# A change to a kernel

A Trainium2 kernel in raw Bass. Each change is traced through the code before it is run; then its result is given, and at the end why.

## The inputs

From the reference program:

~~~python
kernel_name = 'mk_xattn_seq_d2_seqx_r4_7daf2f'
~~~

The reference program's inputs, by name, type and shape:

~~~text
x: float32 [8, 256, 512]
ctx_2048: float32 [8, 256, 512]
mask_1x1xSxS2_fc1: float32 [1, 1, 256, 256]
mask_Bx1xSxS2_ff1: float32 [8, 1, 256, 256]
mask_Bx1x2048_bf1: bool [8, 1, 512]
L0_xattn_ln1_s: float32 [512]
L0_xattn_ln1_b: float32 [512]
L0_xattn_w_qkv: float32 [512, 1536]
L0_xattn_b_qkv: float32 [1536]
L0_xattn_w_ao: float32 [512, 512]
L0_xattn_b_ao: float32 [512]
L0_xattn_ln2_s: float32 [512]
L0_xattn_ln2_b: float32 [512]
L0_xattn_w_q: float32 [512, 512]
L0_xattn_b_q: float32 [512]
L0_xattn_w_kv: float32 [512, 1024]
L0_xattn_b_kv: float32 [1024]
L0_xattn_w_co: float32 [512, 512]
L0_xattn_b_co: float32 [512]
L0_xattn_ln3_s: float32 [512]
L0_xattn_ln3_b: float32 [512]
L0_xattn_w1: float32 [512, 2048]
L0_xattn_b1: float32 [2048]
L0_xattn_w2: float32 [2048, 512]
L0_xattn_b2: float32 [512]
L1_xattn_Wq: float32 [256, 256]
L1_xattn_bq: float32 [256]
L1_xattn_Wk: float32 [256, 256]
L1_xattn_bk: float32 [256]
L1_xattn_Wv: float32 [256, 256]
L1_xattn_bv: float32 [256]
~~~

## The kernel

This version passes the check below. Parts that the changes do not touch are left out, as marked.

~~~python
import concourse.bass as bass
from concourse import mybir
from contextlib import ExitStack
F32 = mybir.dt.float32
F32R = mybir.dt.float32r
U8 = mybir.dt.uint8
ALU = mybir.AluOpType
ACT = mybir.ActivationFunctionType
AX = mybir.AxisListType
P = 128
B, S, H = 8, 256, 512
NT = S // P
KT = H // P
NH, HD = 16, 32
HPG = P // HD
F = 4 * H
EPS = 1e-5
DMA = 16
def counted_to(engine, value):
    return value if isinstance(value, int) else engine.to_reg(value)
def attention_phase(nc, name, cross, x_in, x_out, context, mask, w_qkv, w_out, bias_qk, bias_v,
                    bias_o, ln_s, ln_b):
    NQK = 8
# ... lines 24 to 30 stand in the diff
        def sb(n, shape, dtype=F32):
            return ctx.enter_context(nc.sbuf_tensor(f"{name}_{n}", shape, dtype))
        def pb(n, shape):
            return ctx.enter_context(nc.psum_tensor(f"{name}_{n}", shape, F32))
# ... lines 35 to 37 left out
        w_hi = sb("w_hi", [P, KT, 3 * H], F32R)
        w_lo = sb("w_lo", [P, KT, 3 * H], F32R)
        wo_hi = sb("wo_hi", [P, KT, H], F32R)
        wo_lo = sb("wo_lo", [P, KT, H], F32R)
        bqk = sb("bqk", [P, NQK])
        bv_row = sb("bv_row", [P, H])
        bo_row = sb("bo_row", [P, H])
        lns = sb("lns", [P, KT])
        lnb = sb("lnb", [P, KT])
        ident = sb("ident", [P, P])
        neg_half = sb("neg_half", [P, NT])
        x_ln = sb("x_ln", [P, NT, H])
        x_res = sb("x_res", [P, NT, H])
# ... lines 51 to 57 stand in the diff
            c_nat = sb("c_nat", [P, NT, H])
            c_hi = sb("c_hi", [P, KT, S], F32R)
            c_lo = sb("c_lo", [P, KT, S], F32R)
        qk_hi = sb("qk_hi", [P, NQK, S], F32R)
# ... lines 62 to 68 stand in the diff
        NS = 4
        sc = sb("sc", [P, NS, 2, NT, S])
        neg_max = sb("neg_max", [P, NS, 2, NT])
        sums = sb("sums", [P, 2, NT, HPG])
        recip = sb("recip", [P, 2, NT, HPG])
        recip_b = sb("recip_b", [P, NT, HPG, HD])
        probs_t = sb("probs_t", [P, 2, HPG, NT, S])
        recip_t = sb("recip_t", [P, S])
# ... lines 77 to 82 stand in the diff
        ps_t = pb("ps_t", [P, 2, NT, S])
        ps_r = pb("ps_r", [P, 2 * S])
        ps_c = pb("ps_c", [P, 2 * S])
        ps_p = pb("ps_p", [P, 2, H])
        ps_p4 = ps_p[:, :, :].rearrange("p b (k s) -> p (b k) s", k=2)
# ... lines 88 to 92 left out
        c_loaded, c_turned = sem("c_loaded"), sem("c_turned")
        c_copied, c_hi_made, c_lo_made = sem("c_copied"), sem("c_hi_made"), sem("c_lo_made")
# ... lines 95 to 97 left out
        z_made, turned, y_made = sem("z_made"), sem("turned"), sem("y_made")
        y_hi_made, y_lo_made = sem("y_hi_made"), sem("y_lo_made")
        qk_summed, qk_hi_made, qk_lo_made = sem("qk_summed"), sem("qk_hi_made"), sem("qk_lo_made")
# ... lines 101 to 106 left out
        pv_summed, cx_made = sem("pv_summed"), sem("cx_made")
        cx_hi_made, cx_lo_made = sem("cx_hi_made"), sem("cx_lo_made")
        o_summed, res_biased, x_made = sem("o_summed"), sem("res_biased"), sem("x_made")
        WCHUNKS = 4
        NCONST = 5
        with nc.Block() as block:
            @block.sync
            def _(sp):
# ... lines 115 to 117 left out
                def load_c(b):
                    sp.dma_start(c_nat[:, :, :], context[b].rearrange("(j p) d -> p j d", p=P)
                                 ).then_inc(c_loaded, DMA)
# ... lines 121 to 126 left out
                def store(b):
                    sp.wait_ge(x_made, NT * b + NT)
                    sp.dma_start(x_out[b].rearrange("(j p) d -> p j d", p=P), x_res[:, :, :]
                                 ).then_inc(stored, DMA)
                def stack(half, b, first=False):
                    n_qk_lo_made = counted_to(sp, NQK * b + 4 * half + 4)
                    n_scored = counted_to(sp, PAIRS * (b - 1) + 4 * half + 4)
                    sp.wait_ge(ident_made, 1)
                    sp.wait_ge(qk_lo_made, n_qk_lo_made)
                    if not first:
                        sp.wait_ge(scored, n_scored)
                    for kind in range(2):
# ... lines 139 to 141 left out
                        for r, src in enumerate(blocks):
                            for i in range(HPG):
                                sp.dma_start(
                                    dst[HD * r:HD * r + HD, 8 * half + i:8 * half + 8:HPG, :].bitcast(F32),
                                    src[HD * i:HD * i + HD, n:n + 2, :].bitcast(F32)
                                ).then_inc(stacked[half], DMA)
                def weights(c):
                    if c >= 2:
                        sp.wait_ge(w_lo_made, c - 1)
                    src = w_qkv[:, c * H:c * H + H] if c < 3 else w_out
# ... lines 152 to 159 left out
                sp.dma_start(bv_row[:, :], bias_v.broadcast_to([P, H])).then_inc(consts_loaded, DMA)
                sp.dma_start(bo_row[:, :], bias_o.broadcast_to([P, H])).then_inc(consts_loaded, DMA)
                load_mask(0)
                if cross:
# ... lines 164 to 170 stand in the diff
                load_res(0)
                if cross:
                    sp.wait_ge(c_turned, 2)
                    load_c(1)
                    sp.wait_ge(mask_made, 1)
# ... lines 176 to 192 stand in the diff
                            load_mask(b + 2)
                step(0, first=True)
                with sp.Fori(1, B - 2) as b:
                    step(b)
                step(B - 2, more=False)
# ... lines 198 to 201 left out
            def _(pool):
# ... lines 203 to 208 left out
                def make_rstd(b):
# ... lines 210 to 213 left out
                    if not isinstance(b, int) or b > 0:
                        pool.wait_ge(z_made, n_z_made)
                    nc.gpsimd.tensor_scalar(rstd[:, :], mean_var[:, :, 1], 1.0, EPS, ALU.mult, ALU.add
# ... lines 217 to 220 left out
                def round_y(b, first=False):
                    n_y_made = counted_to(pool, KT * b + KT)
                    n_v_summed = counted_to(pool, NT * b)
                    pool.wait_ge(ident_made, 1)
                    pool.wait_ge(y_made, n_y_made)
                    if not first:
                        pool.wait_ge(v_summed, n_v_summed)
                    nc.gpsimd.tensor_scalar(y_hi[:, :, :], y[:, :, :], 1.0, 0.0, ALU.mult, ALU.add
                                            ).then_inc(y_hi_made, 1)
                def round_c(b, first=False):
# ... lines 231 to 236 left out
                    nc.gpsimd.tensor_scalar(c_hi[:, :, :], y[:, :, :], 1.0, 0.0, ALU.mult, ALU.add
                                            ).then_inc(c_hi_made, 1)
                def bias_res(b):
                    pool.wait_ge(res_loaded, DMA * b + DMA)
                    nc.gpsimd.tensor_tensor(x_res[:, :, :], x_res[:, :, :],
                                            bo_row[:, :].unsqueeze(1).to_broadcast([P, NT, H]),
                                            ALU.add).then_inc(res_biased, 1)
                def round_cx(b, first=False):
                    n_cx_made = counted_to(pool, GROUPS * b + GROUPS)
                    n_o_summed = counted_to(pool, NT * b)
                    pool.wait_ge(ident_made, 1)
                    pool.wait_ge(cx_made, n_cx_made)
                    if not first:
                        pool.wait_ge(o_summed, n_o_summed)
                    nc.gpsimd.tensor_scalar(cx_hi[:, :, :], cx[:, :, :], 1.0, 0.0, ALU.mult, ALU.add
                                            ).then_inc(cx_hi_made, 1)
                make_rstd(0)
                round_y(0, True)
                if cross:
                    round_c(0, True)
                make_rstd(1)
# ... lines 258 to 273 stand in the diff
                    step(b)
                step(B - 2, more=False)
                step(B - 1, last=True, more=False)
                round_cx(B - 1)
            @block.scalar
            def _(act):
                def round_w(c):
# ... lines 281 to 295 stand in the diff
                def copy_c(b):
                    act.wait_ge(y_lo_made, b + 1)
                    for i in range(2):
                        act.wait_ge(c_turned, 2 * b + i + 1)
                        nc.scalar.activation(y[:, 2 * i:2 * i + 2, :], ps_p4[:, 2 * i:2 * i + 2, :],
                                             ACT.Copy).then_inc(c_copied, 1)
                def round_qk(b, c, first=False):
                    kind, tiles = CHUNKS[c]
                    for i, t in enumerate(tiles):
                        n = 2 * c + i
                        act.wait_ge(qk_summed, NQK * b + n + 1)
                        if i == 0 and c % 2 == 0 and not first:
                            act.wait_ge(stacked[c // 2], STACK_DMAS * DMA * b)
                        col = 4 * kind + t
                        nc.scalar.activation(qk_hi[:, n, :], ps_p[:, i, 0:S], ACT.Identity,
                                             bias=bqk[:, col:col + 1]).then_inc(qk_hi_made, 1)
                def exps(b, u, first=False):
                    if u % 2 == 0 and not (first and u < 4):
                        act.wait_ge(recip_made, GROUPS * b + u // 2 - 1)
                    for i in range(4):
                        h, t = i // 2, i % 2
                        act.wait_ge(masked, 4 * (PAIRS * b + u) + i + 1)
# ... lines 318 to 322 left out
                def copy_probs(b, u, first=False):
                    g = u // 2
                    if u % 2 == 0 and not (first and g < 2):
                        act.wait_ge(pv_summed, GROUPS * b + g - 1)
                    act.wait_ge(probs_turned, 2 * (PAIRS * b + u) + 2)
                    nc.scalar.activation(probs_t[:, g % 2, 2 * (u % 2):2 * (u % 2) + 2, :, :],
                                         ps_t[:, :, :, :], ACT.Copy).then_inc(probs_made, 1)
                def copy_recip(b, g):
                    act.wait_ge(recip_turned, GROUPS * b + g + 1)
                    if not (isinstance(b, int) and b == 0 and g == 0):
                        act.wait_ge(cx_made, GROUPS * b + g)
                    nc.scalar.activation(recip_t[:, :], ps_r[:, 0:S], ACT.Copy).then_inc(recip_copied, 1)
# ... lines 335 to 341 stand in the diff
                    round_qk(0, c, True)
# ... lines 343 to 369 stand in the diff
                    dve.wait_ge(w_hi_made, c + 1)
                    hi = w_hi[:, :, c * H:c * H + H] if c < 3 else wo_hi[:, :, :]
                    lo = w_lo[:, :, c * H:c * H + H] if c < 3 else wo_lo[:, :, :]
                    nc.vector.tensor_tensor(lo, stage[c % 2], hi.bitcast(F32), ALU.subtract
                                            ).then_inc(w_lo_made, 1)
                def norm_stats(b):
                    dve.wait_ge(x_loaded, DMA * b + DMA)
                    for j in range(NT):
                        nc.vector.bn_stats(stats[:, j, :], x_ln[:, j, :]).then_inc(stats_made, 1)
# ... lines 379 to 383 left out
                def normalise(b):
                    dve.wait_ge(rstd_made, b + 1)
                    for j in range(NT):
                        nc.vector.tensor_scalar(x_ln[:, j, :], x_ln[:, j, :], mean_var[:, j, 0:1],
                                                rstd[:, j:j + 1], ALU.subtract, ALU.mult
                                                ).then_inc(z_made, 1)
                def split_y(b):
                    dve.wait_ge(y_hi_made, b + 1)
                    nc.vector.tensor_tensor(y_lo[:, :, :], y[:, :, :], y_hi[:, :, :].bitcast(F32),
                                            ALU.subtract).then_inc(y_lo_made, 1)
                def split_c(b):
                    dve.wait_ge(c_hi_made, b + 1)
                    nc.vector.tensor_tensor(c_lo[:, :, :], y[:, :, :], c_hi[:, :, :].bitcast(F32),
                                            ALU.subtract).then_inc(c_lo_made, 1)
                def split_qk(b, c):
                    kind, tiles = CHUNKS[c]
                    for i, t in enumerate(tiles):
                        n = 2 * c + i
                        dve.wait_ge(qk_hi_made, NQK * b + n + 1)
                        col = 4 * kind + t
                        nc.vector.scalar_tensor_tensor(
# ... lines 405 to 416 stand in the diff
                    if not (isinstance(b, int) and b == 0):
                        dve.wait_ge(masked, 4 * PAIRS * b)
                    nc.vector.tensor_scalar(mask_mul[:, :, :], mask_raw[:, :, :], HD ** -0.5, None,
                                            ALU.mult).then_inc(mask_mul_made, 1)
                    nc.vector.tensor_scalar(mask_add[:, :, :], mask_raw[:, :, :], 10000.0, -10000.0,
                                            ALU.mult, ALU.add).then_inc(mask_made, 1)
                def mask_scores(b, u, first=False):
                    if u == 0 and (first or cross):
                        dve.wait_ge(mask_made, b + 1)
                    dve.wait_ge(scored, PAIRS * b + u + 1)
                    if not (first and u < NS):
                        dve.wait_ge(probs_turned, 2 * (PAIRS * b + u - NS + 1))
# ... lines 429 to 434 left out
                    n_multiplied = counted_to(dve, PAIRS * b + u + 1)
                    dve.wait_ge(ident_made, 1)
                    dve.wait_ge(multiplied, n_multiplied)
                    for i in range(4):
                        h, t = i // 2, i % 2
                        nc.vector.tensor_tensor_reduce(
                            out=sc[:, s, h, t, :], in0=sc[:, s, h, t, :], in1=mask_add[:, t, :],
                            scale=-1.0, scalar=3e38, op0=ALU.add, op1=ALU.min,
                            accum_out=neg_max[:, s, h, t:t + 1]).then_inc(masked, 1)
                def recips(b, g):
                    dve.wait_ge(exped, 4 * (PAIRS * b + 2 * g + 2))
                    nc.vector.reciprocal(recip[:, g % 2, :, :], sums[:, g % 2, :, :]).then_inc(recip_made, 1)
                    dve.wait_ge(recip_made, GROUPS * b + g + 1)
                    if not (isinstance(b, int) and b == 0 and g == 0):
                        dve.wait_ge(recip_turned, GROUPS * b + g)
                    nc.vector.tensor_copy(recip_b[:, :, :, :].rearrange("p t h d -> p (t h) d"),
                                          recip[:, g % 2, :, :].rearrange("p t h -> p (t h)")
                                          .unsqueeze(2).to_broadcast([P, NT * HPG, HD])
                                          ).then_inc(recip_spread, 1)
                def scale_cx(b, g, first=False):
                    if g == 0 and not first:
                        dve.wait_ge(cx_lo_made, b)
                    dve.wait_ge(pv_summed, GROUPS * b + g + 1)
                    dve.wait_ge(recip_copied, GROUPS * b + g + 1)
                    nc.vector.tensor_tensor(cx[:, g, :], ps_c[:, 0:S], recip_t[:, :], ALU.mult
                                            ).then_inc(cx_made, 1)
                def split_cx(b):
                    dve.wait_ge(cx_hi_made, b + 1)
                    nc.vector.tensor_tensor(cx_lo[:, :, :], cx[:, :, :], cx_hi[:, :, :].bitcast(F32),
                                            ALU.subtract).then_inc(cx_lo_made, 1)
                def add_res(b):
                    dve.wait_ge(res_biased, b + 1)
                    for j in range(NT):
                        dve.wait_ge(o_summed, NT * b + j + 1)
                        nc.vector.tensor_tensor(x_res[:, j, :], ps_p[:, j, :], x_res[:, j, :], ALU.add
                                                ).then_inc(x_made, 1)
# ... lines 471 to 474 left out
                split_y(0)
                if cross:
                    split_c(0)
# ... lines 478 to 521 stand in the diff
                add_res(B - 1)
            @block.tensor
            def _(pe):
                def passes(out, lhs, rhs, l_slice, r_slice, steps, done):
# ... lines 526 to 539 left out
                def turn_x(b, first=False):
                    if first:
                        pe.wait_ge(ident_made, 3)
                    else:
# ... lines 544 to 564 stand in the diff
                        if c > 0:
                            pe.wait_ge(qk_lo_made, NQK * b + 2 * c - 1 + i)
                        col = (4 * kind + t) * P
                        passes(ps_p[:, i, 0:S], (w_hi, w_lo), src, lambda w, k: w[:, k, col:col + P],
                               lambda a, k: a[:, k, :], KT, qk_summed)
                def project_v(b):
                    src = (c_hi, c_lo) if cross else (y_hi, y_lo)
                    for j in range(NT):
                        pe.wait_ge(qk_lo_made, NQK * b + NQK - 1 + j)
                        passes(ps_p[:, j, :], src, (w_hi, w_lo), lambda a, k: a[:, k, j * P:j * P + P],
                               lambda w, k: w[:, k, 2 * H:3 * H], KT, v_summed)
                def project_o(b):
                    pe.wait_ge(cx_lo_made, b + 1)
                    for j in range(NT):
                        passes(ps_p[:, j, :], (cx_hi, cx_lo), (wo_hi, wo_lo),
                               lambda a, k: a[:, k, j * P:j * P + P], lambda w, k: w[:, k, :],
                               KT, o_summed)
                def scores(b, u, first=False):
                    if u % 4 == 0:
                        pe.wait_ge(stacked[u // 4], STACK_DMAS * DMA * (b + 1))
                    if not (first and u == 0):
                        pe.wait_ge(multiplied, PAIRS * b + u)
                    for h in range(2):
                        for t in range(NT):
                            ins = nc.tensor.matmul(ps_s[:, h, t, :],
                                                   q_stack[0:3 * HD, 2 * u + h, t * P:t * P + P],
                                                   k_stack[0:3 * HD, 2 * u + h, :], start=True, stop=True)
                    ins.then_inc(scored, 1)
                def turn_probs(b, u, first=False):
                    pe.wait_ge(exped, 4 * (PAIRS * b + u) + 4)
                    if not (first and u == 0):
                        pe.wait_ge(probs_made, PAIRS * b + u)
                    for h in range(2):
                        for k in range(NT):
                            for t in range(NT):
                                ins = nc.tensor.transpose(ps_t[:, h, k, t * P:t * P + P],
# ... lines 601 to 607 stand in the diff
                    for t in range(NT):
                        ins = nc.tensor.transpose(ps_r[:, t * P:t * P + P],
                                                  recip_b[:, t, :, :].rearrange("p h d -> p (h d)"),
                                                  ident[:, :])
                    ins.then_inc(recip_turned, 1)
                    pe.wait_ge(probs_made, PAIRS * b + 2 * g + 2)
                    if g == 0:
                        pe.wait_ge(v_made, NT * b + NT)
                    if not (first and g == 0):
                        pe.wait_ge(cx_made, GROUPS * b + g)
                    for k in range(NT):
# ... lines 619 to 625 stand in the diff
                if cross:
                    turn_c(0)
                pe.wait_ge(w_lo_made, WCHUNKS)
# ... lines 629 to 665 stand in the diff
        nc.all_engine_barrier()
def mlp_phase(nc, x_in, x_out, w1, w2, b1, b2, ln_s, ln_b):
    name = "mlp"
    MT = F // P
# ... lines 670 to 673 left out
    with ExitStack() as ctx:
        sems = []
        def sb(n, shape, dtype=F32):
            return ctx.enter_context(nc.sbuf_tensor(f"{name}_{n}", shape, dtype))
# ... lines 678 to 682 left out
        w1_hi = sb("w1_hi", [P, KT, F], F32R)
        w1_lo = sb("w1_lo", [P, KT, F], F32R)
        w2_hi = sb("w2_hi", [P, MT, H], F32R)
        w2_lo = sb("w2_lo", [P, MT, H], F32R)
        stage = sb("stage", [P, 2, KT, H])
        b1_col = sb("b1_col", [P, MT])
        b2_row = sb("b2_row", [P, H])
        lns = sb("lns", [P, KT])
        lnb = sb("lnb", [P, KT])
        ident = sb("ident", [P, P])
        neg_half = sb("neg_half", [P, NT])
        x_ln = sb("x_ln", [P, NT, H])
        x_res = sb("x_res", [P, NT, H])
# ... lines 696 to 713 left out
        z_made, turned, y_made = sem("z_made"), sem("turned"), sem("y_made")
        y_hi_made, y_lo_made = sem("y_hi_made"), sem("y_lo_made")
        h_summed, g_made = sem("h_summed"), sem("g_made")
        g_hi_made, g_lo_made = sem("g_hi_made"), sem("g_lo_made")
        o_added, res_biased, x_made = sem("o_added"), sem("res_biased"), sem("x_made")
# ... lines 719 to 721 left out
        with nc.Block() as block:
            @block.sync
            def _(sp):
# ... lines 725 to 730 left out
                def store(b):
                    sp.wait_ge(x_made, NT * b + NT)
# ... lines 733 to 735 left out
                for c in range(WCHUNKS):
# ... lines 737 to 741 left out
                    if c == 1:
# ... lines 743 to 745 left out
                        sp.dma_start(b2_row[:, :], b2.broadcast_to([P, H])).then_inc(consts_loaded, DMA)
                load_res(0)
                sp.wait_ge(turned, 2)
                load_x(1)
                def step(b, first=False, last=False):
                    if not first:
                        store(b - 1)
                        sp.wait_ge(stored, DMA * b)
                        load_res(b)
                    if not last:
                        sp.wait_ge(turned, 2 * (b + 2))
                        load_x(b + 2)
# ... lines 758 to 765 left out
            def _(pool):
# ... lines 767 to 784 left out
                def round_y(b, par, early=False):
# ... lines 786 to 788 left out
                    pool.wait_ge(y_made, n_y_made)
# ... lines 790 to 793 left out
                def round_g(b, m, first=False):
# ... lines 795 to 800 left out
                    nc.gpsimd.tensor_scalar(g_hi[:, m % RING, :, :], g[:, m % 2, :, :], 1.0, 0.0,
                                            ALU.mult, ALU.add).then_inc(g_hi_made, 1)
                make_rstd(0, True)
                round_y(0, 0, True)
                def step(b, par, first=False, last=False):
                    for m in range(M):
                        round_g(b, m, first)
                        if m == 2:
# ... lines 809 to 811 left out
                            nc.gpsimd.tensor_tensor(x_res[:, :, :], x_res[:, :, :],
                                                    b2_row[:, :].unsqueeze(1).to_broadcast([P, NT, H]),
                                                    ALU.add).then_inc(res_biased, 1)
# ... lines 815 to 824 left out
            def _(act):
# ... lines 826 to 829 left out
                def scale_y(b, first=False):
                    for k in range(KT):
                        if k % 2 == 0:
                            act.wait_ge(turned, 2 * b + k // 2 + 1)
                        if k == 0 and not first:
                            act.wait_ge(y_lo_made, b)
                        nc.scalar.activation(y[:, k, :], ps_x[:, k, :], ACT.Identity,
                                             bias=lnb[:, k:k + 1], scale=lns[:, k:k + 1]
                                             ).then_inc(y_made, 1)
# ... lines 839 to 850 left out
                def step(b, first=False, last=False):
                    for m in range(M):
                        gelus(b, m, first)
                        if first and m < 4:
                            round_w(4 + m)
                        if m == 5 and not last:
                            scale_y(b + 1)
# ... lines 858 to 862 left out
            def _(dve):
# ... lines 864 to 868 left out
                def norm_stats(b):
                    dve.wait_ge(x_loaded, DMA * b + DMA)
                    for j in range(NT):
                        nc.vector.bn_stats(stats[:, j, :], x_ln[:, j, :]).then_inc(stats_made, 1)
# ... lines 873 to 883 left out
                def split_y(b, par):
                    dve.wait_ge(y_hi_made, b + 1)
                    nc.vector.tensor_tensor(y_lo[:, par, :, :], y[:, :, :],
                                            y_hi[:, par, :, :].bitcast(F32), ALU.subtract
                                            ).then_inc(y_lo_made, 1)
# ... lines 889 to 893 left out
                def add_res(b, par):
                    dve.wait_ge(res_biased, b + 1)
                    dve.wait_ge(o_added, M * b + M)
                    for j in range(NT):
                        nc.vector.tensor_tensor(x_res[:, j, :], ps_o[:, par, j, :], x_res[:, j, :],
                                                ALU.add).then_inc(x_made, 1)
# ... lines 900 to 924 left out
            def _(pe):
                def turn_x(b):
                    pe.wait_ge(z_made, NT * b + NT)
                    for i in range(2):
# ... lines 929 to 932 left out
                        ins.then_inc(turned, 1)
                def hidden(b, m, par, first=False):
                    if m == 0:
                        pe.wait_ge(y_lo_made, b + 1)
# ... lines 937 to 948 left out
                def output(b, m, par, first=False):
                    pe.wait_ge(g_lo_made, M * b + m + 1)
                    if m == 0 and not first:
                        pe.wait_ge(x_made, NT * (b - 1))
# ... lines 953 to 965 left out
                def step(b, par, first=False, second=False, last=False):
                    for m in range(M):
                        hidden(b, m, par, first)
                        if m >= LAG:
                            if first and m % 2 == 0:
                                pe.wait_ge(w_lo_made, 4 + m // 2)
                            output(b, m - LAG, par, first or second)
                        elif not first:
                            output(b - 1, m + M - LAG, 1 - par)
                        if m == 4 and not last:
                            pe.wait_ge(y_made, KT * b + KT)
                            turn_x(b + 1)
# ... lines 978 to 989 left out
def style_phase(nc, x_in, context, keep, out, wq, wk, wv, b_stack, minus_lo, bv):
    name = "style"
    C, T = S, H
    CT = C // P
# ... lines 994 to 998 left out
    GROUPS = NH // 4
# ... lines 1000 to 1016 left out
    def index(s, t):
        return sum(4 + len(e) for e in EXTRAS[:s]) + t
# ... lines 1019 to 1025 left out
    def extra_turns(s, before=False, tail=0):
# ... lines 1027 to 1029 left out
    with ExitStack() as ctx:
        sems = []
        def sb(n, shape, dtype=F32):
            return ctx.enter_context(nc.sbuf_tensor(f"{name}_{n}", shape, dtype))
# ... lines 1034 to 1046 left out
        bv_row = sb("bv_row", [P, C])
# ... lines 1048 to 1072 left out
        second = sb("second", [P, 2, CT, T])
# ... lines 1074 to 1113 left out
        with nc.Block() as block:
            @block.sync
            def _(sp):
# ... lines 1117 to 1141 left out
                sp.dma_start(bv_row[:, :], bv.broadcast_to([P, C])).then_inc(consts_loaded, DMA)
# ... lines 1143 to 1167 left out
            def _(pool):
# ... lines 1169 to 1180 left out
                def round_xc(b, first=False):
# ... lines 1182 to 1187 left out
                    for i in range(2):
                        nc.gpsimd.tensor_scalar(xc_hi[:, i, :, :], xc[:, i, :, :], 1.0, 0.0,
                                                ALU.mult, ALU.add).then_inc(xc_hi_made, 1)
# ... lines 1191 to 1354 left out
            def _(dve):
# ... lines 1356 to 1365 left out
                def stack(b, s, t, kind, j, first=False):
                    order = [("qk".index(k), jj) for ss in (*range(3, NH), *range(3))
                             for k, jj in EXTRAS[ss] if k in ("q", "k")]
                    n = 2 * NB * (b + (1 if s >= 3 else 0)) + order.index((kind, j)) + 1
                    dve.wait_ge(neg_hi_made, n)
                    if not first:
                        done = 8 * HG * (b if s >= 3 else b - 1) + 16 * (j // 2 + 1)
                        dve.wait_ge(rescored, done)
                    nc.vector.scalar_tensor_tensor(
                        out=(q_stack, k_stack)[kind][:, j, :], in0=ps_a[:, bank(s, t), :],
                        scalar=bias[:, kind, j:j + 1], in1=neg_hi[:, kind, :].bitcast(F32),
                        op0=ALU.add, op1=ALU.add).then_inc(turn_read, 1)
                def bias_v_rows(b, par, s, t, i, first=False):
                    if i == 0 and not first:
                        dve.wait_ge(weighed, HG * b)
                    dve.wait_ge(turn_filled, turn(b, s, t) + 1)
                    nc.vector.tensor_tensor(
                        vv[:, 1 - par, 2 * i:2 * i + 2, :, 0:D],
                        ps_a[:, bank(s, t), :].rearrange("p (t h d) -> p t h d", t=2, d=D),
                        bv_row[:, :].rearrange("p (h d) -> p h d", d=D).unsqueeze(1)
                        .to_broadcast([P, 2, NH, D]), ALU.add).then_inc(v_made, 1)
                    dve.wait_ge(v_made, 2 * (b + 1) + i + 1)
                    dve.sem_inc(turn_read, 1)
# ... lines 1389 to 1498 left out
                nc.vector.tensor_reduce(minus_odd[:, :], ident[0:2 * HT, 1:2 * HT:2], axis=AX.X,
                                        op=ALU.add, negate=True).then_inc(odd_made, 1)
# ... lines 1501 to 1751 left out
~~~

## The check

Each version is built for the chip and then run in the instruction-level simulator with its race detector on. The run must end, and the outputs must be finite and agree with the reference within bounds. A version can fail by a data race, a semaphore race, a deadlock, NaN or inf, wrong values, a read of memory that it has not written, or a refusal by the build. The simulator fills memory that was never written with NaN and refuses most reads of bytes that still belong to an earlier tile.

## Change 1, to the kernel above

~~~diff
--- before.py
+++ after.py
@@ -24,7 +24,7 @@
     PAIRS = NH // 2
     GROUPS = NH // HPG
     STACK_DMAS = 2 * 3 * HPG
-    QK_SLOTS = (3, 4, 5, 6)
+    QK_SLOTS = (3, 4, 6, 7)
     CHUNKS = [(0, (0, 1)), (1, (0, 1)), (0, (2, 3)), (1, (2, 3))]
     with ExitStack() as ctx:
         sems = []
@@ -51,7 +51,6 @@
         stats = sb("stats", [P, NT, 6])
         mean_var = sb("mean_var", [P, NT, 2])
         rstd = sb("rstd", [P, NT])
-        y = sb("y", [P, KT, S])
         y_hi = sb("y_hi", [P, KT, S], F32R)
         y_lo = sb("y_lo", [P, KT, S], F32R)
         if cross:
@@ -62,7 +61,7 @@
         qk_lo = sb("qk_lo", [P, NQK, S], F32R)
         q_stack = sb("q_stack", [P, NH, S], F32R)
         k_stack = sb("k_stack", [P, NH, S], F32R)
-        v = sb("v", [P, NT, H])
+        v = sb("v", [P, 2, NT, H])
         mask_raw = sb("mask_raw", [P, NT, S])
         mask_mul = sb("mask_mul", [P, NT, S])
         mask_add = sb("mask_add", [P, NT, S])
@@ -77,6 +76,7 @@
         cx = sb("cx", [P, GROUPS, S])
         cx_hi = sb("cx_hi", [P, GROUPS, S], F32R)
         cx_lo = sb("cx_lo", [P, GROUPS, S], F32R)
+        y = x_ln[:, :, :].rearrange("p j d -> p (j d)").rearrange("p (k s) -> p k s", k=KT)
         stage = [probs_t[:, i, :, :, :].rearrange("p h t s -> p (h t s)")
                  .rearrange("p (k n) -> p k n", k=KT) for i in range(2)]
         ps_s = pb("ps_s", [P, 2, NT, S])
@@ -164,7 +164,7 @@
                     load_c(0)
                 weights(2)
                 weights(3)
-                sp.wait_ge(turned, 2)
+                sp.wait_ge(c_lo_made if cross else y_lo_made, 1)
                 load_x(1)
                 stack(0, 0, True)
                 stack(1, 0, True)
@@ -176,17 +176,18 @@
                     load_mask(1)
                 def step(b, first=False, last=False, more=True):
                     if more and not last:
-                        sp.wait_ge(turned, 2 * (b + 2))
+                        if cross:
+                            sp.wait_ge(c_turned, 2 * (b + 2))
+                            load_c(b + 2)
+                        sp.wait_ge(c_lo_made if cross else y_lo_made, b + 2)
                         load_x(b + 2)
+                    if not last:
+                        stack(0, b + 1)
                     if not first:
                         store(b - 1)
                         sp.wait_ge(stored, DMA * b)
                         load_res(b)
                     if not last:
-                        stack(0, b + 1)
-                        if cross and more:
-                            sp.wait_ge(c_turned, 2 * (b + 2))
-                            load_c(b + 2)
                         stack(1, b + 1)
                         if cross and more:
                             sp.wait_ge(mask_made, b + 2)
@@ -258,16 +259,16 @@
                 pool.wait_ge(consts_loaded, DMA * NCONST)
                 bias_res(0)
                 def step(b, first=False, last=False, more=True):
-                    if not first:
-                        round_cx(b - 1, isinstance(b, int) and b == 1)
                     if not last:
                         round_y(b + 1)
                         if cross:
                             round_c(b + 1)
                     if not first:
-                        bias_res(b)
+                        round_cx(b - 1, isinstance(b, int) and b == 1)
                     if more:
                         make_rstd(b + 2)
+                    if not first:
+                        bias_res(b)
                 step(0, first=True)
                 step(1)
                 with pool.Fori(2, B - 2) as b:
@@ -281,15 +282,10 @@
                     act.wait_ge(w_loaded[c % 2], DMA * (c // 2 + 1))
                     dst = w_hi[:, :, c * H:c * H + H] if c < 3 else wo_hi[:, :, :]
                     nc.scalar.activation(dst, stage[c % 2], ACT.Copy).then_inc(w_hi_made, 1)
-                def scale_y(b, first=False):
+                def scale_y(b):
                     for k in range(KT):
-                        if k % 2 == 0:
-                            act.wait_ge(turned, 2 * b + k // 2 + 1)
-                        if k == 0 and not first:
-                            if cross:
-                                act.wait_ge(c_lo_made, b)
-                            else:
-                                act.wait_ge(y_lo_made, b)
+                        if k == 0:
+                            act.wait_ge(turned, 2 * b + 2)
                         nc.scalar.activation(y[:, k, :], ps_p4[:, k, :], ACT.Identity,
                                              bias=lnb[:, k:k + 1], scale=lns[:, k:k + 1]
                                              ).then_inc(y_made, 1)
@@ -335,7 +331,7 @@
                 for c in range(WCHUNKS):
                     round_w(c)
                 act.wait_ge(consts_loaded, DMA * NCONST)
-                scale_y(0, True)
+                scale_y(0)
                 if cross:
                     copy_c(0)
                 for c in range(4):
@@ -343,27 +339,30 @@
                 act.wait_ge(w_lo_made, WCHUNKS)
                 def step(b, first=False, last=False):
                     for u in range(PAIRS):
-                        if u >= 1:
-                            copy_probs(b, u - 1, first)
+                        if u == 7 and not last:
+                            round_qk(b + 1, 3)
+                        if u >= 2:
+                            copy_probs(b, u - 2, first)
                         elif not first:
-                            copy_probs(b - 1, PAIRS - 1)
+                            copy_probs(b - 1, PAIRS - 2 + u)
                         exps(b, u, first)
-                        if u == 1 and not first:
-                            copy_recip(b - 1, GROUPS - 1)
-                        if u in (3, 5, 7):
-                            copy_recip(b, (u - 3) // 2)
-                        if u == 2 and not last:
+                        if u in (0, 2) and not first:
+                            copy_recip(b - 1, GROUPS - 2 + u // 2)
+                        if u in (4, 6):
+                            copy_recip(b, (u - 4) // 2)
+                        if u == 1 and not last:
                             scale_y(b + 1)
-                        if u == 3 and cross and not last:
+                        if u == 2 and cross and not last:
                             copy_c(b + 1)
-                        if u in QK_SLOTS and not last:
+                        if u in QK_SLOTS[:3] and not last:
                             round_qk(b + 1, QK_SLOTS.index(u))
                 step(0, first=True)
                 with act.Fori(1, B - 1) as b:
                     step(b)
                 step(B - 1, last=True)
-                copy_probs(B - 1, PAIRS - 1)
-                copy_recip(B - 1, GROUPS - 1)
+                for i in range(2):
+                    copy_probs(B - 1, PAIRS - 2 + i)
+                    copy_recip(B - 1, GROUPS - 2 + i)
             @block.vector
             def _(dve):
                 def split_w(c):
@@ -405,12 +404,12 @@
                             out=qk_lo[:, n, :], in0=ps_p[:, i, 0:S], scalar=bqk[:, col:col + 1],
                             in1=qk_hi[:, n, :].bitcast(F32), op0=ALU.add, op1=ALU.subtract
                         ).then_inc(qk_lo_made, 1)
-                def bias_v_rows(b, first=False):
+                def bias_v_rows(b, par, first=False):
                     if not first:
-                        dve.wait_ge(pv_summed, GROUPS * b)
+                        dve.wait_ge(pv_summed, GROUPS * (b - 1))
                     for j in range(NT):
                         dve.wait_ge(v_summed, NT * b + j + 1)
-                        nc.vector.tensor_tensor(v[:, j, :], ps_p[:, j, :], bv_row[:, :], ALU.add
+                        nc.vector.tensor_tensor(v[:, par, j, :], ps_p[:, j, :], bv_row[:, :], ALU.add
                                                 ).then_inc(v_made, 1)
                 def make_mask(b):
                     dve.wait_ge(mask_loaded, DMA * b + DMA)
@@ -478,44 +477,47 @@
                 for c in range(4):
                     split_qk(0, c)
                 dve.wait_ge(consts_loaded, DMA * NCONST)
-                bias_v_rows(0, True)
+                bias_v_rows(0, 0, True)
                 make_mask(0)
                 norm_stats(1)
                 normalise(1)
-                def step(b, first=False, last=False, more=True):
+                def step(b, par, first=False, last=False, more=True, second=False):
                     for u in range(PAIRS):
                         mask_scores(b, u, first)
                         if u == 0 and not first:
+                            bias_v_rows(b, par, second)
+                        if u == 1 and not first:
                             recips(b - 1, GROUPS - 1)
-                        if u in (2, 4, 6):
-                            recips(b, (u - 2) // 2)
-                        if u == 1 and not first:
-                            scale_cx(b - 1, GROUPS - 1)
-                            bias_v_rows(b)
                         if u in (3, 5, 7):
-                            scale_cx(b, (u - 3) // 2, first)
-                        if u == 2 and not first:
-                            split_cx(b - 1)
-                        if u == 3:
-                            if not last:
-                                split_y(b + 1)
-                            if not first:
-                                add_res(b - 1)
+                            recips(b, (u - 3) // 2)
+                        if u in (1, 3) and not first:
+                            scale_cx(b - 1, GROUPS - 2 + u // 2, False)
+                        if u in (5, 7):
+                            scale_cx(b, (u - 5) // 2, first)
+                        if u == 2 and not last:
+                            split_y(b + 1)
                         if u == 3 and cross and not last:
                             split_c(b + 1)
+                        if u == 4 and not first:
+                            split_cx(b - 1)
                         if u in QK_SLOTS and not last:
                             split_qk(b + 1, QK_SLOTS.index(u))
                         if more and u == 5:
                             norm_stats(b + 2)
+                        if u == 5 and not first:
+                            add_res(b - 1)
                         if more and u == 6:
                             normalise(b + 2)
                     if cross and not last:
                         make_mask(b + 1)
-                step(0, first=True)
-                with dve.Fori(1, B - 2) as b:
-                    step(b)
-                step(B - 2, more=False)
-                step(B - 1, last=True, more=False)
+                step(0, 0, first=True)
+                step(1, 1, second=True)
+                with dve.Fori(1, (B - 2) // 2) as i:
+                    step(2 * i, 0)
+                    step(2 * i + 1, 1)
+                step(B - 2, 0, more=False)
+                step(B - 1, 1, last=True, more=False)
+                scale_cx(B - 1, GROUPS - 2)
                 recips(B - 1, GROUPS - 1)
                 scale_cx(B - 1, GROUPS - 1)
                 split_cx(B - 1)
@@ -544,21 +546,19 @@
                         pe.wait_ge(v_made, NT * b)
                     pe.wait_ge(z_made, NT * b + NT)
                     turn(x_ln, turned)
-                def turn_c(b, after_o=None):
+                def turn_c(b):
                     pe.wait_ge(c_loaded, DMA * b + DMA)
                     pe.wait_ge(y_made, KT * b + KT)
-                    if after_o is not None:
-                        pe.wait_ge(x_made, NT * after_o + NT)
                     turn(c_nat, c_turned)
                 def project_qk(b, c, after_o=None):
                     kind, tiles = CHUNKS[c]
                     src = (c_hi, c_lo) if cross and kind else (y_hi, y_lo)
                     if c == 0:
                         pe.wait_ge(y_lo_made, b + 1)
-                        if after_o is not None:
-                            pe.wait_ge(x_made, NT * after_o + NT)
                         if cross:
                             pe.wait_ge(c_copied, 2 * b + 2)
+                    if c == 2 and after_o is not None:
+                        pe.wait_ge(x_made, NT * after_o + NT)
                     if c == 1 and cross:
                         pe.wait_ge(c_lo_made, b + 1)
                     for i, t in enumerate(tiles):
@@ -601,7 +601,7 @@
                                                           sc[:, u % NS, h, t, k * P:k * P + P],
                                                           ident[:, :])
                         ins.then_inc(probs_turned, 1)
-                def weigh_v(b, g, first=False):
+                def weigh_v(b, g, par, first=False):
                     pe.wait_ge(recip_spread, GROUPS * b + g + 1)
                     if not (first and g == 0):
                         pe.wait_ge(recip_copied, GROUPS * b + g)
@@ -619,7 +619,7 @@
                         for h in range(HPG):
                             ins = nc.tensor.matmul(
                                 ps_c[HD * h:HD * h + HD, 0:S],
-                                v[:, k, (HPG * g + h) * HD:(HPG * g + h) * HD + HD],
+                                v[:, par, k, (HPG * g + h) * HD:(HPG * g + h) * HD + HD],
                                 probs_t[:, g % 2, h, k, :], start=(k == 0), stop=(k == NT - 1))
                     ins.then_inc(pv_summed, 1)
                 turn_x(0, True)
@@ -629,37 +629,41 @@
                 for c in range(4):
                     project_qk(0, c)
                 project_v(0)
-                def step(b, first=False, last=False):
+                def step(b, par, first=False, last=False):
                     for u in range(PAIRS):
                         scores(b, u, first)
-                        if u == 2 and not last:
+                        if u == 7 and not last:
+                            project_qk(b + 1, 3)
+                        if u >= 2:
+                            turn_probs(b, u - 2, first)
+                        elif not first:
+                            turn_probs(b - 1, PAIRS - 2 + u)
+                        if u == 1 and not last:
                             turn_x(b + 1)
-                        if u >= 1:
-                            turn_probs(b, u - 1, first)
-                        elif not first:
-                            turn_probs(b - 1, PAIRS - 1)
-                        if u in (3, 5, 7):
-                            weigh_v(b, (u - 3) // 2, first)
-                        if u == 1 and not first:
-                            weigh_v(b - 1, GROUPS - 1)
-                        if u == 3 and not first:
+                        if u in (0, 2) and not first:
+                            weigh_v(b - 1, GROUPS - 2 + u // 2, 1 - par)
+                        if u in (4, 6):
+                            weigh_v(b, (u - 4) // 2, par, first)
+                        if u == 2 and cross and not last:
+                            turn_c(b + 1)
+                        if u == 5 and not first:
                             if last:
                                 pe.wait_ge(v_made, NT * b + NT)
                             else:
-                                pe.wait_ge(y_made, KT * b + 2 * KT)
+                                pe.wait_ge(qk_lo_made, NQK * b + NQK + 4)
                             project_o(b - 1)
-                        if u == 3 and cross and not last:
-                            turn_c(b + 1, None if first else b - 1)
-                        if u in QK_SLOTS and not last:
-                            project_qk(b + 1, QK_SLOTS.index(u), None if first or cross else b - 1)
+                        if u in QK_SLOTS[:3] and not last:
+                            project_qk(b + 1, QK_SLOTS.index(u), None if first else b - 1)
                     if not last:
                         project_v(b + 1)
-                step(0, first=True)
-                with pe.Fori(1, B - 1) as b:
-                    step(b)
-                step(B - 1, last=True)
-                turn_probs(B - 1, PAIRS - 1)
-                weigh_v(B - 1, GROUPS - 1)
+                step(0, 0, first=True)
+                with pe.Fori(0, (B - 2) // 2) as i:
+                    step(2 * i + 1, 1)
+                    step(2 * i + 2, 0)
+                step(B - 1, 1, last=True)
+                for i in range(2):
+                    turn_probs(B - 1, PAIRS - 2 + i)
+                    weigh_v(B - 1, GROUPS - 2 + i, 1)
                 pe.wait_ge(x_made, NT * (B - 1))
                 project_o(B - 1)
         nc.clear_and_free_semaphores(sems)
~~~

### Trace

1. Hunks in order.
   - `QK_SLOTS` becomes (3, 4, 6, 7).
   - The `y` buffer goes; `y` becomes a view of `x_ln` (NT*H = 1024 = KT*S floats).
   - `v` gains a parity axis.
   - sync: `load_x` waits on `c_lo_made`/`y_lo_made`; `load_c` and `stack(0)` move ahead of the store.
   - gpsimd: `round_cx` and `bias_res` move later.
   - scalar: `scale_y` waits only for `turned`; probs lag 2; `round_qk(b+1, 3)` at the head of u=7.
   - vector: `bias_v_rows` at u=0, recips/scale_cx/split_cx/add_res shifted, loops unrolled by two.
   - tensor: lag 2, project_o at u=5, waits moved.

2. Space. `y` frees 4 KiB per partition, `v` adds 4 KiB; net zero. The view `y` is fp32 on SBUF with the partition axis first, legal for each engine that used it.

3. Aliasing `y` on `x_ln`. Writers: `load_x`, `normalise`, `scale_y`, `copy_c`. Does `scale_y(b)` overwrite `x_ln` while a transpose reads it? `act.wait_ge(turned, 2 * b + 2)` at k=0 means both increments of `turn(x_ln, turned)`, so all transposes are done. Does `load_x(b+2)` arrive before y's readers finish? The readers are round_y, split_y, round_c, split_c; `c_lo_made >= b+2` follows split_c(b+1), which waits for c_hi. split_y precedes split_c on vector, and `copy_c` waits `y_lo_made >= b+1`, so this closes. Without cross, `y_lo_made` follows y_hi. The dropped scale_y wait on `c_lo_made >= b` is replaced by load_x(b+1) waiting on c_lo_made b+1, then x_loaded, bn_stats, z_made, turned.

4. `norm_stats(b+2)` at vector u=5 waits for x_loaded, hence c_lo_made b+2, made at u=3 of step b by `split_c(b + 1)`. In order. `normalise(b+2)` at u=6 needs `rstd_made`; gpsimd runs round_y(b+1), round_c(b+1), round_cx(b-1), make_rstd(b+2). round_cx needs cx_made GROUPS*b, done at vector u=3. `make_rstd` waits for stats from u=5. No cycle there.

5. Sync order in step b: load_c(b+2) waits `c_turned 2*(b+2)`, from tensor u=2; load_x waits c_lo_made b+2 (vector u=3); stack(0,b+1) waits qk_lo_made NQK*(b+1)+4 (vector u=4, chunk 1) and `scored >= 8*b+4`; store(b-1) waits x_made (vector u=5); stack(1) waits qk_lo_made 8(b+1)+8 (u=7). Could x_made depend on something later in sync? add_res(b-1) needs res_biased b, from bias_res(b-1) run in the previous step, on load_res(b-1). Good. bias_res(b) comes after make_rstd(b+2) and waits res_loaded b+1, which follows store(b-1); nothing before that on gpsimd depends on it. At step b+1 gpsimd starts with round_y(b+2).

6. Tensor u=5 in middle step b: `qk_lo_made >= 8b+12`, i.e. chunks 0 and 1 of b+1. Chunk 0 at u=3, chunk 1 at u=4 on tensor, scalar and vector; vector reaches u=4 split_qk then u=5. On vector, mask_scores(b,5) waits scored for u=5, issued on tensor before that wait. Scalar round_qk chunk 1 at u=4 sits after copy_recip(b,0), needing weigh_v(b,0)'s transposes at tensor u=4, issued before project_qk. Vector recips(b,0) at u=3 needs exps of u=0,1. project_o also needs cx_lo_made b: split_cx(b-1) at vector u=4, needing cx_hi from round_cx. Vector u=4 split_cx precedes split_qk(…,1), both before u=5. round_cx(b-1) on gpsimd waits cx_made 4b, from vector u=3. Closed.

7. project_qk(b+1, 2) at u=6 waits x_made 2*(b-1)+2, from add_res(b-1) at vector u=5, on o_summed. Among the earlier items at vector u=5, scale_cx(b,0) and norm_stats(b+2) need pv_summed from weigh_v(b,0) at tensor u=4 and the load. Closed. project_qk(…,3) at tensor u=7 comes after scores(b,7); each pass waits for the `qk_lo_made` counts 8(b+1)+5 and +6, which vector makes at u=6. Vector at u=7 does mask_scores(b,7) then recips(b,2), which needs exped 4*(8b+6), exps u=5; then scale_cx(b,1), needing weigh_v(b,1) at tensor u=6 and copy_recip(b,1) at scalar u=6. Scalar u=7 round_qk(…,3) runs before exps(7): it needs qk_summed from tensor u=7, which needs only vector u=6. Vector u=6 has normalise(b+2), needing gpsimd. No cycle.

8. ps_p banks: scale_y(b+1) at scalar u=1 reads ps_p4 after turn_x(b+1) at tensor u=1. turn_x's non-first branch waits `v_made >= NT*b` with argument b+1, i.e. 2(b+1): bias_v_rows(b) done at vector u=0. In the last-step tail, `v_made NT*b+NT` precedes project_o. turn_c waits y_made KT*(b+1)+KT, so scale_y has read. project_qk(b+1,0) waits c_copied, so copy_c has read ps_p. Its i>0 follows. project_v(b+1) waits `qk_lo_made` 8(b+1)+7+j, for chunk 3. project_o at u=5 over both ps_p banks: chunk 1 fully consumed. Closed.

9. ps_p after the previous step: bias_v_rows(b) waits `v_summed`, produced at the end of tensor step b-1, and `pv_summed >= 4*(b-1)`, so all of v's parity from b-2 is read. weigh_v(b,0) waits `v_made >= 2b+2`. weigh_v(b-1, 2 and 3) uses 1-par. Loop parities: vector 2i → 0, tensor 2i+1 → 1. With B=8: vector steps 0, 1, then i=1,2 → 2..5, 6, 7. Tensor 0; i=0..2 → 1..6; 7. Complete.

10. Lag 2 against NS=4. mask_scores(b,u) waits probs_turned 2*(8b+u-3), i.e. turn_probs of u-4. Tensor's turn_probs(u-4) happens at its u-2, earlier. scores(u) waits multiplied 8b+u. exps at even u wait recip_made 4b+u/2-1: at u=0 that is 4b-1, recips(b-1,2), at vector u=7 of b-1. At u=2, 4b: recips(b-1,3) at vector u=1, which needs exps(b-1,7). At u=4, 4b+1: recips(b,0) at vector u=3. Closed. The `sums` reuse by parity therefore holds.

11. copy_probs(b,u) at even u waits pv_summed 4b+g-1. At scalar u+2: u=0, g=0 runs at scalar u=2, needs 4b-1, weigh_v(b-1,2) at tensor u=0. For u=2, g=1 at scalar u=4: needs 4b, weigh_v(b-1,3) at tensor u=2, which needs copy_probs(b-1,7) at scalar u=1 and copy_recip(b-1,3)? In weigh_v only `recip_copied >= 4b-1` is visible, satisfied by copy_recip(b-1,2) at scalar u=0. recip_spread 4b comes from recips(b-1,3), vector u=1. That group's cx_made wait, 4b-1, is scale_cx(b-1,2) at vector u=1, after recips(b-1,3). Does recips(b-1,3) wait for `recip_turned >= 4b-1`, from weigh_v(b-1,2) at tensor u=0? Yes, available, since its recip_spread came at vector u=7 of b-1.

12. `scale_cx(b - 1, GROUPS - 2 + u // 2, False)`: u=1 gives 2, u=3 gives 3. `recips(b, 0)` at u=3 precedes scale_cx(b-1,3) and waits recip_turned 4b, tensor u=2. scale_cx(b,0) at u=5 waits `cx_lo_made >= b`, made at u=4. `round_cx` at gpsimd waits o_summed 2*(b-1), earlier. In the tail vector runs scale_cx(7,2), recips(7,3), scale_cx(7,3). Tensor runs turn_probs(6), weigh_v(2), turn_probs(7), weigh_v(3); the last waits cx_made 31, from scale_cx(7,2). Scalar interleaves copies and copy_recip identically. recips(7,3) needs recip_turned 31. All meet.

13. Startup: sync waits c_lo_made 1 before load_x(1), then stack(0,0); vector does split_c(0), split_qk, bias_v_rows, make_mask, norm_stats(1). Is pool's make_rstd(1) after round_c(0)? Yes. In step 0, round_qk(1,0) for c=0 waits stacked. Semaphore reuse: `stacked[0]` for b+1 is issued only after qk_lo_made, whose round_qk waited for the earlier total, so increments do not overlap. stack(0,b+1) overwriting q_stack waits scored 8b+4. Closed.

14. Race detector on wait coverage: copying `load_c(b+2)` ahead of load_x only needs c_turned, satisfied. load_c(1) before mask_made(0)? unchanged. add_res on ps_p after o_summed, and project_qk(…,2) waits x_made. For step 0, `after_o` None: project_qk(1,2) in ps_p waits qk_lo_made only, which covers chunk 1. For the first step after, project_v's ps_p writes follow chunk 3 reads.

15. Same-engine y hazards: the scale_y write of `x_ln` follows vector's normalise through z_made and turned; load_x overwrites after split_c on vector and round_c on gpsimd, whose c_hi_made split_c awaited. `bn_stats` and bn_aggr read x_ln before normalise. Transitively covered.

16. Nothing fails. The riskiest new access is `load_x(b + 2)` over the `y` view, closed by `sp.wait_ge(c_lo_made if cross else y_lo_made, b + 2)`. Next is the crowded order at u=5, where every wait points to earlier work. The forecast is a pass, with residual doubt in the omitted lines.

Verdict before the run: it passes the check (chance of passing: 77 in 100).

### Result

The version passed the check.

## Why change 1 passed

A near version was refused by the build:

~~~text
AssertionError: ran out of SBUF while allocating tensor cross_cx_lo (dt.float32r[128, 4, 256]); need 4096B, have 2976B (base=226368, top=229344)
  line 1754, in kernel: program(nc, *args)
  line 1702, in program: attention_phase(nc, "cross", True, x1, x2, context, mask2, w_qkv2, w_o2, b_qk2, b_v2, b_o2,
  line 79, in attention_phase: cx_lo = sb("cx_lo", [P, GROUPS, S], F32R)
  line 32, in sb: return ctx.enter_context(nc.sbuf_tensor(f"{name}_{n}", shape, dtype))
~~~

From that version to this one (the hunks that bear on the fault; 6 others are left out):

~~~diff
--- before.py
+++ after.py
@@ -52,5 +52,4 @@
         mean_var = sb("mean_var", [P, NT, 2])
         rstd = sb("rstd", [P, NT])
-        y = sb("y", [P, KT, S])
         y_hi = sb("y_hi", [P, KT, S], F32R)
         y_lo = sb("y_lo", [P, KT, S], F32R)
@@ -78,4 +77,5 @@
         cx_hi = sb("cx_hi", [P, GROUPS, S], F32R)
         cx_lo = sb("cx_lo", [P, GROUPS, S], F32R)
+        y = x_ln[:, :, :].rearrange("p j d -> p (j d)").rearrange("p (k s) -> p k s", k=KT)
         stage = [probs_t[:, i, :, :, :].rearrange("p h t s -> p (h t s)")
                  .rearrange("p (k n) -> p k n", k=KT) for i in range(2)]
@@ -165,5 +165,5 @@
                 weights(2)
                 weights(3)
-                sp.wait_ge(turned, 2)
+                sp.wait_ge(c_lo_made if cross else y_lo_made, 1)
                 load_x(1)
                 stack(0, 0, True)
@@ -177,9 +177,9 @@
                 def step(b, first=False, last=False, more=True):
                     if more and not last:
-                        sp.wait_ge(turned, 2 * (b + 2))
+                        if cross:
+                            sp.wait_ge(c_turned, 2 * (b + 2))
+                            load_c(b + 2)
+                        sp.wait_ge(c_lo_made if cross else y_lo_made, b + 2)
                         load_x(b + 2)
-                    if cross and more and not last:
-                        sp.wait_ge(c_turned, 2 * (b + 2))
-                        load_c(b + 2)
                     if not last:
                         stack(0, b + 1)
@@ -283,13 +283,8 @@
                     dst = w_hi[:, :, c * H:c * H + H] if c < 3 else wo_hi[:, :, :]
                     nc.scalar.activation(dst, stage[c % 2], ACT.Copy).then_inc(w_hi_made, 1)
-                def scale_y(b, first=False):
+                def scale_y(b):
                     for k in range(KT):
-                        if k % 2 == 0:
-                            act.wait_ge(turned, 2 * b + k // 2 + 1)
-                        if k == 0 and not first:
-                            if cross:
-                                act.wait_ge(c_lo_made, b)
-                            else:
-                                act.wait_ge(y_lo_made, b)
+                        if k == 0:
+                            act.wait_ge(turned, 2 * b + 2)
                         nc.scalar.activation(y[:, k, :], ps_p4[:, k, :], ACT.Identity,
                                              bias=lnb[:, k:k + 1], scale=lns[:, k:k + 1]
~~~

The tightest point is SBUF space. `v = sb("v", [P, 2, NT, H])` adds 2*512*4 = 4096 bytes per partition. The near version kept `y = sb("y", [P, KT, S])`, also 4*256*4 = 4096. By its message, `cross_cx_lo` started at 226368 and needed 4096, ending at 230464, which is 1120 past top 229344. This version allocates no `y`; it is a view of `x_ln`, so `cx_lo` should start near 222272 and leave about 2976 bytes. The message gives that space rule.

The saving moves the risk to aliasing: `load_x`, `normalise`, `scale_y` and `copy_c` all write the same bytes. The code orders them. `act.wait_ge(turned, 2 * b + 2)` at `k == 0` holds `scale_y` until both `turned` increments. Waiting for one increment per pair of `k` would let the first writes land while, likely, transposes still read `x_ln`. `sp.wait_ge(c_lo_made if cross else y_lo_made, b + 2)` holds `load_x(b + 2)` until the last reader of `y` for batch `b + 1` has finished; the old wait on `turned` would not. These waits differ from the near version, but it was refused at build, so how the view behaves under the old waits is not run.

The trace in hindsight. The forecast was right. Step 2 decided the space ("net zero": 4096 out, 4096 in) and step 3 the aliasing.

One false step and one loosely worded one:
- Step 3, "replaced by load_x(b+1) waiting on c_lo_made b+1": before `scale_y(b)` the load is `load_x(b)`, which waits for count `b`.
- Step 11, "only `recip_copied >= 4b-1` is visible": this is loose rather than wrong. It answers whether `copy_recip(b-1,3)` is needed, and the count 4b-1 is right, but `weigh_v` also prints waits on `recip_spread`, `probs_made`, `cx_made` and, at `g == 0`, `v_made`; the step itself goes on to use `recip_spread` and `cx_made`.

Step 15's "bn_aggr" reading `x_ln` is a guess; the printed reader in `norm_stats` is `bn_stats`. Steps 3 and 4 lean on the left-out body of `turn` and the left-out lines of `make_rstd`.

The pass settles the residual doubt in the omitted lines for this build and simulator run; a chip run is not run.

To carry over. When a doubled SBUF buffer is paid for by making another a view, add up the bytes, then check that each writer of the shared bytes waits for the last reader under the other name.
